# A change to a kernel

A Trainium2 kernel in Tile. Each change is traced through the code before it is run; then its result is given, and at the end why.

## The inputs

The reference program's inputs, by name, type and shape:

~~~text
x: float32 [8, 64, 64, 192]
L0_conv_W_in: float32 [768, 192]
L0_conv_conv_w: float32 [384, 1, 3, 3]
L0_conv_conv_b: float32 [384]
L0_conv_x_proj_weight: float32 [2, 70, 384]
L0_conv_A_logs: float32 [12]
L0_conv_Ds: float32 [12]
L0_conv_dt_bias: float32 [12]
L0_conv_init_states: float32 [12, 64, 32]
L0_conv_W_out: float32 [192, 384]
L0_conv_W1: float32 [768, 192]
L0_conv_b1: float32 [768]
L0_conv_W2: float32 [192, 768]
L0_conv_b2: float32 [192]
L1_conv_bn1_g: float32 [96]
L1_conv_bn1_b: float32 [96]
L1_conv_bn1_m: float32 [96]
L1_conv_bn1_v: float32 [96]
L1_conv_bn2_g: float32 [96]
L1_conv_bn2_b: float32 [96]
L1_conv_bn2_m: float32 [96]
L1_conv_bn2_v: float32 [96]
L1_conv_bn3_g: float32 [96]
L1_conv_bn3_b: float32 [96]
L1_conv_bn3_m: float32 [96]
L1_conv_bn3_v: float32 [96]
L1_conv_conv1_w: float32 [3, 3, 96, 96]
L1_conv_conv1_b: float32 [96]
L1_conv_conv2_w: float32 [3, 3, 96, 96]
L1_conv_conv2_b: float32 [96]
L1_conv_conv3_w: float32 [1, 1, 96, 96]
L1_conv_conv3_b: float32 [96]
L1_conv_ln_g: float32 [96]
L1_conv_ln_b: float32 [96]
L1_conv_in_proj_w: float32 [384, 96]
L1_conv_conv2d_w: float32 [3, 3, 1, 192]
L1_conv_conv2d_b: float32 [192]
L1_conv_x_proj_w: float32 [4, 38, 192]
L1_conv_dt_proj_w: float32 [4, 192, 6]
L1_conv_dt_proj_b: float32 [4, 192]
L1_conv_A_logs: float32 [4, 192, 16]
L1_conv_Ds: float32 [4, 192]
L1_conv_out_norm_g: float32 [192]
L1_conv_out_norm_b: float32 [192]
L1_conv_out_proj_w: float32 [96, 192]
~~~

## The kernel

This version passes the check below. Parts that the changes do not touch are left out, as marked.

~~~python
from contextlib import ExitStack
import concourse.bass as bass
import concourse.tile as tile
from concourse import mybir
from concourse.bass import ds
from concourse.masks import make_identity, make_upper_triangular
from concourse._compat import with_exitstack
F32 = mybir.dt.float32
BF16 = mybir.dt.bfloat16
AF = mybir.ActivationFunctionType
ALU = mybir.AluOpType
PSUM = bass.MemoryType.PSUM
DRAM = bass.MemoryType.DRAM
HH = WW = 64
L = HH * WW
PW = WW + 2
C = 192
CH = C // 2
NB = L // 512
RB = 512 // WW
TAPS = [(dy, dx) for dy in range(3) for dx in range(3)]
INNER0 = 384
NJ = INNER0 // 128
NH, HP, N0 = 6, 64, 32
# ... lines 25 to 30 stand in the diff
UD = 128 // NS
UN = 128 // UD
NXP = 4 * NS + 2 * RK
def reversed_free(ap):
    part, (step, n) = ap.ap
    return bass.AP(ap.tensor, ap.offset + (n - 1) * step, [list(part), [-step, n]])
def wh(ap):
    return ap.rearrange("p (h w) -> p w h", h=HH)
def wh_to_hw(ap):
    return ap.rearrange("p (w h) -> p h w", w=WW)
def bcast(ap, axis, n):
    ap = ap.unsqueeze(axis)
    shape = list(ap.shape)
    shape[axis] = n
    return ap.to_broadcast(shape)
def clear_border(nc, pad):
    nc.gpsimd.memset(pad[:, 0, :], 0.0)
    nc.gpsimd.memset(pad[:, PW - 1, :], 0.0)
    nc.gpsimd.memset(pad[:, 1 : PW - 1, 0:1], 0.0)
    nc.gpsimd.memset(pad[:, 1 : PW - 1, PW - 1 : PW], 0.0)
def softplus(nc, out, x, a, b):
    nc.vector.scalar_tensor_tensor(a, x, -1.0, x, ALU.mult, ALU.min)
    nc.scalar.activation(a, a, AF.Exp)
    nc.vector.tensor_scalar_add(b, a, 1.0)
    nc.vector.scalar_tensor_tensor(a, b, 1.0, a, ALU.subtract, ALU.subtract)
    nc.scalar.activation(b, b, AF.Ln)
    nc.vector.tensor_sub(b, b, a)
    nc.vector.scalar_tensor_tensor(out, x, 0.0, b, ALU.max, ALU.add)
def diagonals(nc, out, ident, w):
    for t in range(len(TAPS)):
        nc.vector.tensor_scalar_mul(out[:, t, :], ident, w[:, t : t + 1])
def layer0(tc, B, x, p, x1d):
# ... lines 63 to 89 stand in the diff
        make_upper_triangular(nc, tri, val=1.0, diag=True)
        after = cp.tile([128, 128], F32, tag="after", name="after")
        nc.gpsimd.memset(after, 1.0)
        nc.vector.tensor_sub(after, after, tri)
        ones = cp.tile([128, N0], F32, tag="ones", name="ones")
        nc.gpsimd.memset(ones, 1.0)
# ... lines 96 to 322 stand in the diff
        cp = top.enter_context(tc.tile_pool(name="c1", bufs=1))
        dp = top.enter_context(tc.tile_pool(name="d1", bufs=1, space=DRAM))
        def const(src, shape, tag):
            t = cp.tile(shape, F32, tag=tag, name=tag)
            nc.sync.dma_start(out=t, in_=src)
            return t
        k = {}
        for n in ("conv1_w", "conv2_w"):
            k[n] = p[n]
        k["conv3_w"] = const(p["conv3_w"], [CH, CH], "conv3_w")
        k["conv3_b"] = const(p["conv3_b"].unsqueeze(1), [CH, 1], "conv3_b")
        k["in_proj"] = const(p["in_proj"], [CH, 2 * DI], "in_proj")
        k["out_a"] = const(p["out_proj"][0:128], [128, CH], "out_a")
        k["out_b"] = const(p["out_proj"][128:DI], [DI - 128, CH], "out_b")
        k["xp"] = const(p["xp"].rearrange("g t p m -> p g t m"), [128, 2, 3, NXP], "xp")
        k["dtw"] = cp.tile([NXP, 2, 3, 128], F32, tag="dtw", name="dtw")
        nc.sync.dma_start(out=k["dtw"][4 * NS : NXP], in_=p["dtw"].rearrange("g r t m -> r g t m"))
        k["dtb"] = const(p["dtb"].rearrange("g t p -> p g t"), [128, 2, 3], "dtb")
        ds2 = const(p["ds"].rearrange("g t p -> p g t"), [128, 2, 3], "ds2")
        neg_a = const(p["a_logs"].rearrange("g t p u -> p g t u"), [128, 2, 3, UN], "neg_a")
        nc.scalar.activation(neg_a, neg_a, AF.Exp)
        nc.vector.tensor_scalar_mul(neg_a, neg_a, -1.0)
        k["neg_a"] = neg_a
        k["dsum"] = cp.tile([128, 3], F32, tag="dsum", name="dsum")
        nc.vector.tensor_add(k["dsum"], ds2[:, 0, :], ds2[:, 1, :])
        nc.vector.tensor_add(k["dsum"][:, 0:1], k["dsum"][:, 0:1], k["dsum"][:, 1:2])
        for n in ("ln_g", "ln_b"):
            k[n] = const(p[n].unsqueeze(1), [CH, 1], n)
        for n, rows in (("a", slice(0, 128)), ("b", slice(128, DI))):
            size = rows.stop - rows.start
            for v in ("out_norm_g", "out_norm_b"):
                k[v + n] = const(p[v][rows].unsqueeze(1), [size, 1], v + n)
        k["eps"] = cp.tile([128, 1], F32, tag="eps", name="eps")
        nc.gpsimd.memset(k["eps"], 1e-5)
        k["one"] = cp.tile([128, 1], F32, tag="one", name="one")
        nc.gpsimd.memset(k["one"], 1.0)
        k["minus"] = cp.tile([128, 1], F32, tag="minus", name="minus")
        nc.gpsimd.memset(k["minus"], -1.0)
        for i, bias in (("1", None), ("2", "conv1_b"), ("3", "conv2_b")):
            g, b, m, v = (const(p[f"bn{i}_{n}"].unsqueeze(1), [CH, 1], f"bn{i}_{n}") for n in "gbmv")
            nc.scalar.activation(v, v, AF.Sqrt, bias=k["eps"][:CH])
            nc.vector.reciprocal(v, v)
            nc.vector.tensor_mul(g, g, v)
            if bias is None:
                nc.vector.tensor_scalar_mul(m, m, -1.0)
            else:
                cb = const(p[bias].unsqueeze(1), [CH, 1], bias)
                nc.vector.tensor_sub(m, cb, m)
            nc.vector.tensor_mul(m, m, g)
            nc.vector.tensor_add(b, b, m)
            k["s" + i], k["t" + i] = g, b
        ident = cp.tile([128, 128], F32, tag="ident", name="ident")
        make_identity(nc, ident)
        k["ident"] = ident
        for n, size in (("m96", CH), ("m192", DI)):
            k[n] = cp.tile([128, 128], F32, tag=n, name=n)
            nc.gpsimd.memset(k[n], 1.0 / size)
        k["spread"] = cp.tile([96, 4, 128], BF16, tag="spread", name="spread")
        fold = cp.tile([128, 32], F32, tag="fold", name="fold")
        nc.vector.tensor_copy(fold, ident[:, 0:32])
        for r in range(1, 4):
            nc.vector.tensor_add(fold, fold, ident[:, 32 * r : 32 * (r + 1)])
        for j in range(4):
            nc.vector.tensor_copy(
                k["spread"][:, j, :].rearrange("p (n c) -> p n c", c=UD), bcast(fold[:96, UD * j : UD * (j + 1)], 1, NS)
            )
        col = cp.tile([128, UD], F32, tag="col", name="col")
        nc.vector.tensor_copy(col, ident[:, 0:UD])
        for n in range(1, NS):
            nc.vector.tensor_add(col, col, ident[:, UD * n : UD * (n + 1)])
        k["gather"] = cp.tile([128, 4, 32], F32, tag="gather", name="gather")
        nc.gpsimd.memset(k["gather"], 0.0)
        for j in range(4):
            nc.vector.tensor_copy(k["gather"][:, j, UD * j : UD * (j + 1)], col)
        k["dba"] = const(p["dw_b"][0:128].unsqueeze(1), [128, 1], "dba")
        k["dbb"] = cp.tile([128, 1], F32, tag="dbb", name="dbb")
        for half in range(2):
            nc.sync.dma_start(out=k["dbb"][half * 64 : (half + 1) * 64], in_=p["dw_b"][128:DI].unsqueeze(1))
        k["diag_a"] = dp.tile([128, 9, 128], F32, tag="diag_a", name="diag_a")
        k["diag_b"] = dp.tile([64, 9, 128], F32, tag="diag_b", name="diag_b")
        with tc.tile_pool(name="dw1", bufs=1) as tp:
# ... lines 404 to 407 left out
            da = tp.tile([128, 9, 128], F32, tag="da", name="da")
            diagonals(nc, da, ident, dwa)
            nc.sync.dma_start(out=k["diag_a"], in_=da)
            db = tp.tile([64, 9, 128], F32, tag="db", name="db")
            for half in range(2):
                diagonals(nc, db[:, :, half * 64 : (half + 1) * 64], ident[:64, :64], dwb)
            nc.sync.dma_start(out=k["diag_b"], in_=db)
        k["xn"] = dp.tile([CH, L], F32, tag="xn", name="xn")
        with tc.For_i(0, B, 1) as b:
            image1(tc, x1d[ds(b, 1)].rearrange("o c l -> (o c) l"), out[ds(b, 1)].rearrange("o g c l -> (o g) c l"), k)
def image1(tc, x1, out, k):
    nc = tc.nc
    short = x1.rearrange("(i g) l -> g i l", g=2)
    conv_branch(tc, x1[0:CH], short[0], out[0], k)
    with tc.tile_pool(name="u1", bufs=1) as up, tc.tile_pool(name="y1", bufs=1) as yp:
        u = [up.tile([128, L], F32, tag=f"u{t}", name=f"u{t}") for t in range(3)]
        scan_inputs(tc, x1[CH:C], u, k)
        y = [yp.tile([128, L], F32, tag=f"y{t}", name=f"y{t}") for t in range(2)]
        nc.scalar.activation(y[0], u[0], AF.Copy, scale=k["dsum"][:, 0:1])
        nc.scalar.activation(y[1], u[2], AF.Copy, scale=k["dsum"][:, 2:3])
        selective_scan(tc, u, y, k)
        scan_outputs(tc, y, short[1], out[1], k)
def conv_branch(tc, xl, short, out, k):
    nc = tc.nc
    def conv(ps, pad, w, r):
        for t, (dy, dx) in enumerate(TAPS):
            nc.tensor.matmul(
                ps.rearrange("p (h w) -> p h w", w=WW), lhsT=w[:, t, :],
                rhs=pad[:, r * RB + dy : (r + 1) * RB + dy, dx : dx + WW], start=t == 0, stop=t == 8,
            )
    def inner(pad, r, n=RB):
        return pad[:, 1 + r * RB : 1 + r * RB + n, 1 : 1 + WW]
    with (
        tc.tile_pool(name="pad1", bufs=1) as padp,
        tc.tile_pool(name="a1", bufs=3) as ap,
        tc.tile_pool(name="ps1a", bufs=2, space=PSUM) as pp,
    ):
        w1 = padp.tile([CH, 9, CH], F32, tag="w1", name="w1")
        nc.sync.dma_start(out=w1, in_=k["conv1_w"])
        w2 = padp.tile([CH, 9, CH], F32, tag="w2", name="w2")
        nc.sync.dma_start(out=w2, in_=k["conv2_w"])
        pa = padp.tile([CH, PW, PW], F32, tag="pa", name="pa")
        pb = padp.tile([CH, PW, PW], F32, tag="pb", name="pb")
        clear_border(nc, pa)
        clear_border(nc, pb)
        for q in range(4):
            xt = ap.tile([CH, L // 4], F32, tag="xt", name="xt")
            nc.sync.dma_start(out=xt, in_=xl[:, q * L // 4 : (q + 1) * L // 4])
            nc.scalar.activation(
                inner(pa, 2 * q, 2 * RB), xt.rearrange("p (h w) -> p h w", w=WW), AF.Identity, scale=k["s1"], bias=k["t1"]
            )
        for r in range(NB):
            ps = pp.tile([CH, 512], F32, tag="c1", name="ps_c1")
            conv(ps, pa, w1, r)
            nc.scalar.activation(
                inner(pb, r), ps.rearrange("p (h w) -> p h w", w=WW), AF.Relu, scale=k["s2"], bias=k["t2"]
            )
        for r in range(NB):
            cols = slice(r * 512, (r + 1) * 512)
            sh = ap.tile([CH, 512], F32, tag="sh", name="sh")
            nc.sync.dma_start(out=sh, in_=short[:, cols])
            ps = pp.tile([CH, 512], F32, tag="c2", name="ps_c2")
            conv(ps, pb, w2, r)
            y = ap.tile([CH, 512], F32, tag="y", name="y")
            nc.scalar.activation(y, ps, AF.Relu, scale=k["s3"], bias=k["t3"])
            ps = pp.tile([CH, 512], F32, tag="c3", name="ps_c3")
            nc.tensor.matmul(ps, lhsT=k["conv3_w"], rhs=y, start=True, stop=True)
            o = ap.tile([CH, 512], F32, tag="o", name="o")
            nc.scalar.activation(o, ps, AF.Relu, bias=k["conv3_b"])
            nc.vector.tensor_add(o, o, sh)
            nc.sync.dma_start(out=out[:, cols], in_=o)
def scan_inputs(tc, xr, u, k):
    nc = tc.nc
    with (
        tc.tile_pool(name="pad2", bufs=1) as padp,
        tc.tile_pool(name="b1", bufs=2) as bp,
        tc.tile_pool(name="ps1b", bufs=2, space=PSUM) as pp,
    ):
        pa = padp.tile([128, PW, PW], F32, tag="pa", name="pa")
        pb = padp.tile([DI - 128, PW, PW], F32, tag="pb", name="pb")
        diag_a = padp.tile([128, 9, 128], F32, tag="diag_a", name="diag_a")
        nc.sync.dma_start(out=diag_a, in_=k["diag_a"])
        diag_b = padp.tile([64, 9, 128], F32, tag="diag_b", name="diag_b")
        nc.sync.dma_start(out=diag_b, in_=k["diag_b"])
        clear_border(nc, pa)
        clear_border(nc, pb)
        for r in range(NB):
            cols = slice(r * 512, (r + 1) * 512)
            xt = bp.tile([CH, 512], F32, tag="xt", name="xt", bufs=3)
            nc.sync.dma_start(out=xt, in_=xr[:, cols])
            xn = normalized(nc, bp, pp, [xt], [k["m96"][:CH, :CH]], k)[0]
            nc.vector.tensor_scalar(xn, xn, k["ln_g"], k["ln_b"], ALU.mult, ALU.add)
            nc.scalar.dma_start(out=k["xn"][:, cols], in_=xn)
            for pad, c0, c1 in ((pa, 0, 128), (pb, 128, DI)):
                ps = pp.tile([128, 512], F32, tag="in", name="ps_in")
                nc.tensor.matmul(ps[: c1 - c0], lhsT=k["in_proj"][:, c0:c1], rhs=xn, start=True, stop=True)
                nc.vector.tensor_copy(
                    pad[:, 1 + r * RB : 1 + (r + 1) * RB, 1 : 1 + WW],
                    ps[: c1 - c0].rearrange("p (h w) -> p h w", w=WW),
                )
        for r in range(NB):
            cols, rows = slice(r * 512, (r + 1) * 512), slice(r * RB, (r + 1) * RB)
            for pad, diag in ((pa, diag_a), (pb, diag_b)):
                ps = pp.tile([128, 512], F32, tag="cv", name="ps_cv")
                psv = ps.rearrange("p (h w) -> p h w", w=WW)
                for t, (dy, dx) in enumerate(TAPS):
                    nc.tensor.matmul(
                        psv, lhsT=diag[:, t, :], rhs=pad[:, r * RB + dy : (r + 1) * RB + dy, dx : dx + WW],
                        start=t == 0, stop=t == 8,
                    )
                if pad is pa:
                    nc.scalar.activation(u[0][:, cols], ps, AF.Silu, bias=k["dba"])
                    nc.scalar.activation(wh_to_hw(u[1])[:, rows, :], psv, AF.Silu, bias=k["dba"])
                else:
                    lo, hi = slice(0, 64), slice(64, 128)
                    nc.scalar.activation(u[2][lo, cols], ps[lo], AF.Silu, bias=k["dbb"][lo])
                    nc.scalar.activation(wh_to_hw(u[2][hi])[:, rows, :], psv[hi], AF.Silu, bias=k["dbb"][hi])
def normalized(nc, sb, pp, xs, means, k):
    n = max(x.shape[0] for x in xs)
    ps = pp.tile([128, 512], F32, tag="mean", name="ps_mean")
    for i, (x, m) in enumerate(zip(xs, means)):
        nc.tensor.matmul(ps[:n], lhsT=m, rhs=x, start=i == 0, stop=i == len(xs) - 1)
    outs, squares = [], []
    for i, x in enumerate(xs):
        o = sb.tile([x.shape[0], 512], F32, tag=f"nrm{i}", name=f"nrm{i}")
        nc.vector.tensor_sub(o, x, ps[: x.shape[0]])
        s = sb.tile([x.shape[0], 512], F32, tag=f"sq{i}", name=f"sq{i}")
        nc.scalar.activation(s, o, AF.Square)
        outs.append(o)
        squares.append(s)
    ps = pp.tile([128, 512], F32, tag="mean", name="ps_var")
    for i, (x, m) in enumerate(zip(squares, means)):
        nc.tensor.matmul(ps[:n], lhsT=m, rhs=x, start=i == 0, stop=i == len(xs) - 1)
    rstd = sb.tile([n, 512], F32, tag="rstd", name="rstd")
    nc.scalar.activation(rstd, ps[:n], AF.Sqrt, bias=k["eps"][:n])
    nc.vector.reciprocal(rstd, rstd)
    for o in outs:
        nc.vector.tensor_mul(o, o, rstd[: o.shape[0]])
    return outs
def selective_scan(tc, u, y, k):
# ... lines 548 to 550 left out
    halves = [slice(q * 512, (q + 1) * 512) for q in range(LC // 512)]
    steps = [(0, s) for s in range(L // LC)] + [(1, s) for s in reversed(range(L // LC))]
    tiles = [(m, t) for m in range(len(steps)) for t in (0, 2, 1)]
    places = [(j, 2 * half + r) for half in range(2) for j in range(4) for r in range(2)]
# ... lines 555 to 557 left out
    def repeated(rows, inner):
        n = rows.shape[0]
        row, col = [list(d) for d in rows.ap]
        dims = [row, [0, 128 // n]] if inner else [[0, 128 // n], row]
        return bass.AP(rows.tensor, rows.offset, dims + [col])
    with (
        tc.tile_pool(name="w1", bufs=1) as wp,
        tc.tile_pool(name="n1", bufs=2) as np_,
        tc.tile_pool(name="carry", bufs=2) as cp,
        tc.tile_pool(name="dr1", bufs=2, space=DRAM) as dp,
        tc.tile_pool(name="ps1w", bufs=2, space=PSUM) as pw,
        tc.tile_pool(name="ps1y", bufs=1, space=PSUM) as py,
        tc.tile_pool(name="ps1n", bufs=2, space=PSUM) as pn,
    ):
        rows_of, bc_of, delta_of, du_of, carries, accs = {}, {}, {}, {}, {}, {}
        dAs, dBs, hcs = {}, {}, {}
        def project(m):
            g, s = steps[m]
            lo = s * LC
            rows = wp.tile([NXP, LC], F32, tag="rows", name="rows")
            for here in halves:
                ps = pn.tile([128, 512], F32, tag="n", name="ps_xp")
                for t in range(3):
                    pin(nc.tensor.matmul(
                        ps[:NXP], lhsT=k["xp"][:, g, t, :], rhs=u[t][:, lo + here.start : lo + here.stop],
                        start=t == 0, stop=t == 2,
                    ))
                pin(nc.scalar.copy(rows[:, here], ps[:NXP]))
                yield
            bcd = dp.tile([4 * NS, LC], F32, tag="bcd", name="bcd")
            pin(nc.sync.dma_start(out=bcd, in_=rows[0 : 4 * NS]))
            rows_of[m] = rows, bcd
            yield
        def lay(m, e):
            got = []
            for i in range(2):
                t = wp.tile([128, LC], F32, tag=f"bc{i}{e}", name=f"bc{i}{e}")
                at = NS * (2 * i + e)
# ... lines 596 to 598 left out
        def prepare(n):
            m, t = tiles[n]
            g, s = steps[m]
            rows = rows_of[m][0]
            bias = k["dtb"][:, g, t : t + 1]
# ... lines 604 to 687 left out
        def collect(n):
# ... lines 689 to 691 left out
            if t == 1:
                yv, av = wh(y[0])[:, lo // HH : (lo + LC) // HH, :], acc.rearrange("p (w h) -> p w h", h=HH)
            else:
                yv, av = y[t // 2][:, lo : lo + LC], acc
# ... lines 696 to 712 left out
        for q in range(U + BEHIND):
            n, at = divmod(q, UN)
# ... lines 715 to 739 left out
def scan_outputs(tc, y, short, out, k):
    nc = tc.nc
    with (
        tc.tile_pool(name="e1", bufs=2) as ep,
        tc.tile_pool(name="ps1e", bufs=2, space=PSUM) as pp,
    ):
        for r in range(NB):
            cols, rows = slice(r * 512, (r + 1) * 512), slice(r * RB, (r + 1) * RB)
# ... lines 748 to 770 left out
def vision_mamba_pair_kernel(ctx: ExitStack, tc: tile.TileContext, x: bass.AP, p0: dict, p1: dict, out: bass.AP):
    B = x.shape[0]
    scratch = ctx.enter_context(tc.tile_pool(name="x1", bufs=1, space=DRAM))
    x1 = scratch.tile([B, C, L], F32, tag="x1", name="x1")
# ... lines 775 to 792 left out
def _layer1_arrays(np, g):
    same = [f"bn{i}_{n}" for i in (1, 2, 3) for n in "gbmv"]
# ... lines 795 to 806 left out
    d["ds"], d["dtb"] = tiles(g("Ds")), tiles(g("dt_proj_b"))
    a = tiles(g("A_logs")).reshape(2, 3, UN, UD, NS)
    d["a_logs"] = a.transpose(0, 1, 4, 3, 2).reshape(2, 3, 128, UN)
    xp = np.zeros((2, 3, 128, NXP), g("x_proj_w").dtype)
# ... lines 811 to 827 left out
def kernel(**inputs):
# ... lines 829 to 834 left out
    B = given["x"].shape[0]
# ... lines 836 to 843 left out
        return nc.dram_tensor(name, a.shape, _mybir.dt.from_np(a.dtype), kind="ExternalInput").ap()
# ... lines 845 to 852 left out
~~~

## The check

Each version is built for the chip and then run in the instruction-level simulator with its race detector on. The run must end, and the outputs must be finite and agree with the reference within bounds. A version can fail by a data race, a semaphore race, a deadlock, NaN or inf, wrong values, a read of memory that it has not written, or a refusal by the build. The simulator fills memory that was never written with NaN and refuses most reads of bytes that still belong to an earlier tile. Tile gives a tile its slot at its first write; tiles of one tag take their slots in the order in which the code first writes them, while other ready work may be reordered; a deadlock over slots is found when the kernel is built.

## Change 1, to the kernel above

~~~diff
--- before.py
+++ after.py
@@ -25,6 +25,7 @@
 Q = 128
 NC = L // Q
 GC = 8
+NP0 = 2 * N0 + NH
 HID = 4 * C
 DI, NS, RK = 192, 16, 6
 LC = 1024
@@ -63,27 +64,30 @@
     nc = tc.nc
     with ExitStack() as top:
         cp = top.enter_context(tc.tile_pool(name="c0", bufs=1))
+        dp = top.enter_context(tc.tile_pool(name="d0", bufs=1, space=DRAM))
         def const(src, shape, tag):
             t = cp.tile(shape, F32, tag=tag, name=tag)
             nc.sync.dma_start(out=t, in_=src)
             return t
-        w_in = const(p["w_in"].rearrange("(a p) m -> p a m", p=CH), [CH, 2, 2 * INNER0], "w_in")
+        k = {}
+        k["w_in"] = const(p["w_in"].rearrange("(a p) m -> p a m", p=CH), [CH, 2, 2 * INNER0], "w_in")
         cw = const(p["cw"].rearrange("(j p) t -> p j t", p=128), [128, NJ, 9], "cw")
-        cb = const(p["cb"].rearrange("(j p) -> p j", p=128), [128, NJ], "cb")
-        xp = const(p["xp"].rearrange("(j p) k m -> p j k m", p=128), [128, NJ, 2, 2 * N0 + NH], "xp")
-        w_out = const(p["w_out"].rearrange("(j p) m -> p j m", p=128), [128, NJ, C], "w_out")
-        w1 = const(p["w1"].rearrange("(a p) m -> p a m", p=CH), [CH, 2, HID], "w1")
-        b1 = const(p["b1"].rearrange("(f p) -> p f", p=128), [128, HID // 128], "b1")
-        w2 = const(p["w2"].rearrange("(f p) m -> p f m", p=128), [128, HID // 128, C], "w2")
-        b2 = const(p["b2"].rearrange("(a p) -> p a", p=CH), [CH, 2], "b2")
-        h0 = const(p["h0"], [2 * N0, NH * HP], "h0")
+        k["cb"] = const(p["cb"].rearrange("(j p) -> p j", p=128), [128, NJ], "cb")
+        k["xp"] = const(p["xp"].rearrange("(j p) k m -> p j k m", p=128), [128, NJ, 2, NP0], "xp")
+        k["w_out"] = const(p["w_out"].rearrange("(j p) m -> p j m", p=128), [128, NJ, C], "w_out")
+        k["w1"] = const(p["w1"].rearrange("(a p) m -> p a m", p=CH), [CH, 2, HID], "w1")
+        k["b1"] = const(p["b1"].rearrange("(f p) -> p f", p=128), [128, HID // 128], "b1")
+        k["w2"] = const(p["w2"].rearrange("(f p) m -> p f m", p=128), [128, HID // 128, C], "w2")
+        k["b2"] = const(p["b2"].rearrange("(a p) -> p a", p=CH), [CH, 2], "b2")
+        k["h0"] = const(p["h0"], [2 * N0, NH * HP], "h0")
         neg_a = const(p["a_logs"].partition_broadcast(128), [128, 2 * NH], "neg_a")
-        dtb = const(p["dt_bias"].partition_broadcast(128), [128, 2 * NH], "dtb")
-        dk = const(p["ds"].rearrange("k (j p) -> p k j", p=128), [128, 2, NJ], "dk")
+        k["dtb"] = const(p["dt_bias"].partition_broadcast(128), [128, 2 * NH], "dtb")
+        skip = const(p["ds"].partition_broadcast(128), [128, 2, INNER0], "skip")
         nc.scalar.activation(neg_a, neg_a, AF.Exp)
         nc.vector.tensor_scalar_mul(neg_a, neg_a, -1.0)
-        dsum = cp.tile([128, NJ], F32, tag="dsum", name="dsum")
-        nc.vector.tensor_add(dsum, dk[:, 0, :], dk[:, 1, :])
+        k["neg_a"] = neg_a
+        nc.vector.tensor_add(skip[:, 0, :], skip[:, 0, :], skip[:, 1, :])
+        k["skip"] = skip[:, 0, :]
         ident = cp.tile([128, 128], F32, tag="ident", name="ident")
         make_identity(nc, ident)
         tri = cp.tile([128, 128], F32, tag="tri", name="tri")
@@ -96,227 +100,255 @@
         diag = cp.tile([128, NJ, 9, 128], F32, tag="diag", name="diag")
         for j in range(NJ):
             diagonals(nc, diag[:, j], ident, cw[:, j, :])
-        k = {
-            "w_in": w_in, "cb": cb, "xp": xp, "w_out": w_out, "w1": w1, "b1": b1, "w2": w2, "b2": b2, "h0": h0,
-            "neg_a": neg_a, "dtb": dtb, "dsum": dsum, "ident": ident, "tri": tri, "after": after, "ones": ones,
-            "diag": diag,
-        }
+        k.update(ident=ident, tri=tri, after=after, ones=ones, diag=diag)
+        k["xrows"] = dp.tile([L, INNER0], F32, tag="xrows", name="xrows")
+        k["prows"] = dp.tile([L, 2, NP0], F32, tag="prows", name="prows")
+        k["yrows"] = [dp.tile([L, INNER0], F32, tag=f"yrows{d}", name=f"yrows{d}") for d in range(2)]
         with tc.For_i(0, B, 1) as b:
             image0(tc, x[ds(b, 1)].rearrange("o c l -> (o c) l"), x1d[ds(b, 1)].rearrange("o c l -> (o c) l"), k)
 def image0(tc, x, x1, k):
-    nc = tc.nc
-    w_in, diag, cb = k["w_in"], k["diag"], k["cb"]
-    with tc.tile_pool(name="xc0", bufs=1) as xcp, tc.tile_pool(name="y0", bufs=1) as yp:
-        xc = xcp.tile([128, NJ, L], F32, tag="xc", name="xc")
-        with (
-            tc.tile_pool(name="xt0", bufs=1) as xtp,
-            tc.tile_pool(name="pad0", bufs=2) as padp,
-            tc.tile_pool(name="ps0a", bufs=4, space=PSUM) as pp,
-        ):
-            xt = xtp.tile([CH, 2, L], F32, tag="xt", name="xt")
+    with tc.tile_pool(name="ps0", bufs=8, space=PSUM) as pp:
+        conv0(tc, pp, x, k)
+        ssd(tc, pp, k)
+        mlp0(tc, pp, x, x1, k)
+def token_rows(rows, d, c, n):
+    width = 1
+    for v in rows.shape[1:]:
+        width *= v
+    out = []
+    for half in range(2):
+        if d == 0:
+            at, step, chunk = c * Q + half * Q // 2, 1, Q
+        else:
+            at, step, chunk = c * Q // HH + half, WW, Q // HH
+        out.append((at * width, [[step * width, Q // 2], [chunk * width, n]]))
+    return out
+def conv0(tc, pp, x, k):
+    nc = tc.nc
+    with tc.tile_pool(name="pad0", bufs=1) as padp, tc.tile_pool(name="v0", bufs=2) as vp:
+        pads = [[padp.tile([128, RB + 2, PW], F32, tag=f"pad{j}{i}", name=f"pad{j}{i}") for i in range(2)] for j in range(NJ)]
+        for j in range(NJ):
+            for i in range(2):
+                nc.gpsimd.memset(pads[j][i], 0.0)
+        def project(r):
+            xt = vp.tile([CH, 2, 512], F32, tag="xt", name="xt", bufs=3)
+            nc.sync.dma_start(out=xt, in_=x[:, r * 512 : (r + 1) * 512].rearrange("(a p) l -> p a l", p=CH))
+            for j in range(NJ):
+                ps = pp.tile([128, 512], F32, tag="n", name="ps_in")
+                for a in range(2):
+                    nc.tensor.matmul(
+                        ps, lhsT=k["w_in"][:, a, j * 128 : (j + 1) * 128], rhs=xt[:, a, :], start=a == 0, stop=a == 1
+                    )
+                psv = ps.rearrange("p (h w) -> p h w", w=WW)
+                nc.vector.tensor_copy(pads[j][r % 2][:, 1 : 1 + RB, 1 : 1 + WW], psv)
+                if r > 0:
+                    nc.vector.tensor_copy(pads[j][(r - 1) % 2][:, 1 + RB, 1 : 1 + WW], psv[:, 0, :])
+        def convolve(r):
+            xc = vp.tile([128, NJ, 512], F32, tag="xc", name="xc")
+            for j in range(NJ):
+                pad = pads[j][r % 2]
+                if r == NB - 1:
+                    nc.gpsimd.memset(pad[:, 1 + RB, :], 0.0)
+                ps = pp.tile([128, 512], F32, tag="n", name="ps_cv")
+                for t, (dy, dx) in enumerate(TAPS):
+                    nc.tensor.matmul(
+                        ps.rearrange("p (h w) -> p h w", w=WW), lhsT=k["diag"][:, j, t, :],
+                        rhs=pad[:, dy : dy + RB, dx : dx + WW], start=t == 0, stop=t == 8,
+                    )
+                nc.scalar.activation(xc[:, j, :], ps, AF.Silu, bias=k["cb"][:, j : j + 1])
+                if r + 1 < NB:
+                    nc.gpsimd.tensor_copy(pads[j][(r + 1) % 2][:, 0, 1 : 1 + WW], pad[:, RB, 1 : 1 + WW])
+            return xc
+        def turn(r, xc):
+            xo = vp.tile([128, 4, INNER0], F32, tag="xo", name="xo")
+            po = vp.tile([128, 4, 2, NP0], F32, tag="po", name="po")
             for q in range(4):
-                cols = slice(q * L // 4, (q + 1) * L // 4)
-                nc.sync.dma_start(out=xt[:, :, cols], in_=x[:, cols].rearrange("(a p) l -> p a l", p=CH))
-            for j in range(NJ):
-                pad = padp.tile([128, PW, PW], F32, tag="pad", name="pad")
-                clear_border(nc, pad)
-                for r in range(NB):
-                    ps = pp.tile([128, 512], F32, tag="in", name="ps_in")
-                    for a in range(2):
-                        nc.tensor.matmul(
-                            ps, lhsT=w_in[:, a, j * 128 : (j + 1) * 128], rhs=xt[:, a, r * 512 : (r + 1) * 512],
-                            start=a == 0, stop=a == 1,
-                        )
-                    nc.vector.tensor_copy(
-                        pad[:, 1 + r * RB : 1 + (r + 1) * RB, 1 : 1 + WW], ps.rearrange("p (h w) -> p h w", w=WW)
-                    )
-                for r in range(NB):
-                    ps = pp.tile([128, 512], F32, tag="cv", name="ps_cv")
-                    for t, (dy, dx) in enumerate(TAPS):
-                        nc.tensor.matmul(
-                            ps.rearrange("p (h w) -> p h w", w=WW), lhsT=diag[:, j, t, :],
-                            rhs=pad[:, r * RB + dy : (r + 1) * RB + dy, dx : dx + WW],
-                            start=t == 0, stop=t == 8,
-                        )
-                    nc.scalar.activation(xc[:, j, r * 512 : (r + 1) * 512], ps, AF.Silu, bias=cb[:, j : j + 1])
-        y = yp.tile([128, NJ, L], F32, tag="y", name="y")
-        for j in range(NJ):
-            nc.scalar.activation(y[:, j, :], xc[:, j, :], AF.Copy, scale=k["dsum"][:, j : j + 1])
-        ssd(tc, xc, y, k)
-        with (
-            tc.tile_pool(name="m0", bufs=2) as mp,
-            tc.tile_pool(name="ps0c", bufs=8, space=PSUM) as pp,
-        ):
-            for r in range(NB):
-                cols = slice(r * 512, (r + 1) * 512)
-                xt = mp.tile([CH, 2, 512], F32, tag="xt", name="xt", bufs=3)
-                nc.sync.dma_start(out=xt, in_=x[:, cols].rearrange("(a p) l -> p a l", p=CH))
+                here = slice(q * 128, (q + 1) * 128)
+                ps = pp.tile([128, INNER0], F32, tag="n", name="ps_x")
                 for j in range(NJ):
-                    ps = pp.tile([128, 512], F32, tag="ps", name="ps_z")
-                    for a in range(2):
-                        nc.tensor.matmul(
-                            ps, lhsT=w_in[:, a, INNER0 + j * 128 : INNER0 + (j + 1) * 128], rhs=xt[:, a, :],
-                            start=a == 0, stop=a == 1,
-                        )
-                    zs = mp.tile([128, 512], F32, tag="zs", name="zs")
-                    nc.scalar.activation(zs, ps, AF.Silu)
-                    nc.vector.tensor_mul(y[:, j, cols], y[:, j, cols], zs)
-                o = mp.tile([CH, 2, 512], F32, tag="o", name="o")
-                for m in range(2):
-                    ps = pp.tile([128, 512], F32, tag="ps", name="ps_o")
-                    for j in range(NJ):
-                        nc.tensor.matmul(
-                            ps[:CH], lhsT=k["w_out"][:, j, m * CH : (m + 1) * CH], rhs=y[:, j, cols],
-                            start=j == 0, stop=j == NJ - 1,
-                        )
-                    nc.vector.tensor_add(o[:, m, :], ps[:CH], xt[:, m, :])
-                NF = HID // 128
-                h1 = mp.tile([128, NF, 512], F32, tag="h1", name="h1")
-                for f in range(NF):
-                    ps = pp.tile([128, 512], F32, tag="ps", name="ps_h")
-                    for a in range(2):
-                        nc.tensor.matmul(
-                            ps, lhsT=k["w1"][:, a, f * 128 : (f + 1) * 128], rhs=o[:, a, :], start=a == 0, stop=a == 1
-                        )
-                    nc.scalar.activation(h1[:, f, :], ps, AF.Silu, bias=k["b1"][:, f : f + 1])
-                for m in range(2):
-                    ps = pp.tile([128, 512], F32, tag="ps", name="ps_m")
-                    for f in range(NF):
-                        nc.tensor.matmul(
-                            ps[:CH], lhsT=k["w2"][:, f, m * CH : (m + 1) * CH], rhs=h1[:, f, :],
-                            start=f == 0, stop=f == NF - 1,
-                        )
-                    nc.vector.scalar_tensor_tensor(
-                        o[:, m, :], ps[:CH], k["b2"][:, m : m + 1], o[:, m, :], ALU.add, ALU.add
-                    )
-                nc.sync.dma_start(out=x1[:, cols].rearrange("(a p) l -> p a l", p=CH), in_=o)
-def ssd(tc, xc, y, k):
-    nc = tc.nc
-    xp, ident, tri = k["xp"], k["ident"], k["tri"]
+                    nc.tensor.transpose(ps[:, j * 128 : (j + 1) * 128], xc[:, j, here], k["ident"])
+                nc.scalar.copy(xo[:, q, :], ps)
+                ps = pp.tile([128, 2, NP0], F32, tag="n", name="ps_p")
+                for j in range(NJ):
+                    nc.tensor.matmul(ps, lhsT=xc[:, j, here], rhs=k["xp"][:, j], start=j == 0, stop=j == NJ - 1)
+                nc.vector.tensor_copy(po[:, q], ps)
+            rows = slice(r * 512, (r + 1) * 512)
+            nc.sync.dma_start(out=k["xrows"][rows].rearrange("(q p) c -> p q c", p=128), in_=xo)
+            nc.sync.dma_start(out=k["prows"][rows].rearrange("(q p) k m -> p q (k m)", p=128), in_=po.rearrange("p q k m -> p q (k m)"))
+        project(0)
+        for r in range(NB):
+            if r + 1 < NB:
+                project(r + 1)
+            turn(r, convolve(r))
+def ssd(tc, pp, k):
+    nc = tc.nc
+    ident, tri = k["ident"], k["tri"]
     K2 = 2 * NH
-    def tokens(ap, d, c):
-        if d == 0:
-            return ap[:, c * Q : (c + 1) * Q]
-        return wh(ap)[:, c * Q // HH : (c + 1) * Q // HH, :]
-    def split(ap, d):
-        return ap if d == 0 else ap.rearrange("p (w h) -> p w h", h=HH)
-    with (
-        tc.tile_pool(name="g0", bufs=1) as gp,
-        tc.tile_pool(name="s0", bufs=2) as sp,
-        tc.tile_pool(name="ps0w", bufs=2, space=PSUM) as pw,
-        tc.tile_pool(name="ps0n", bufs=4, space=PSUM) as pn,
-    ):
+    def half(t, i):
+        return t[i * Q // 2 : (i + 1) * Q // 2]
+    with tc.tile_pool(name="g0", bufs=2) as gp, tc.tile_pool(name="s0", bufs=2) as sp:
         H = sp.tile([2 * N0, NH, HP], F32, tag="H", name="H")
         nc.scalar.copy(H, k["h0"].rearrange("n (h p) -> n h p", p=HP))
         for g in range(NC // GC):
-            xg = gp.tile([128, NJ, GC * Q], F32, tag="xg", name="xg")
-            for j in range(NJ):
-                w0 = g * GC * Q // HH
-                nc.scalar.copy(xg[:, j, :].rearrange("p (w h) -> p w h", h=HH), wh(xc[:, j, :])[:, w0 : w0 + GC * Q // HH, :])
-            def inputs(j, d, ci):
-                if d == 0:
-                    return xc[:, j, (g * GC + ci) * Q : (g * GC + ci + 1) * Q]
-                return xg[:, j, ci * Q : (ci + 1) * Q]
-            bt = gp.tile([128, GC, 2, N0], F32, tag="bt", name="bt")
-            ct = gp.tile([128, GC, 2, N0], F32, tag="ct", name="ct")
+            pg = gp.tile([128, GC, 2, NP0], F32, tag="pg", name="pg")
+            for d in range(2):
+                for i, (at, dims) in enumerate(token_rows(k["prows"], d, g * GC, GC)):
+                    src = bass.AP(k["prows"].tensor, k["prows"].offset + at + d * NP0, dims + [[1, NP0]])
+                    nc.sync.dma_start(out=half(pg, i)[:, :, d, :], in_=src)
+            both = gp.tile([128, GC, 2, 2, N0], F32, tag="both", name="both")
+            for i in range(2):
+                nc.scalar.copy(both[:, :, i], pg[:, :, :, i * N0 : (i + 1) * N0])
             dt = gp.tile([128, GC, K2], F32, tag="dt", name="dt")
-            for c2 in range(0, GC, 2):
-                ps = pn.tile([128, 2, 2, 2 * N0 + NH], F32, tag="n", name="ps_p")
-                for ci in range(2):
-                    for d in range(2):
-                        for j in range(NJ):
-                            nc.tensor.matmul(
-                                ps[:, ci, d, :], lhsT=inputs(j, d, c2 + ci), rhs=xp[:, j, d, :],
-                                start=j == 0, stop=j == NJ - 1,
-                            )
-                nc.scalar.copy(bt[:, c2 : c2 + 2], ps[:, :, :, 0:N0])
-                nc.scalar.copy(ct[:, c2 : c2 + 2], ps[:, :, :, N0 : 2 * N0])
-                nc.vector.tensor_add(
-                    dt[:, c2 : c2 + 2, :].rearrange("p c (d h) -> p c d h", d=2), ps[:, :, :, 2 * N0 :],
-                    bcast(k["dtb"].rearrange("p (d h) -> p d h", d=2), 1, 2),
-                )
             ta = gp.tile([128, GC * K2], F32, tag="ta", name="ta")
             tb = gp.tile([128, GC * K2], F32, tag="tb", name="tb")
+            nc.vector.tensor_add(
+                dt.rearrange("p c (d h) -> p c d h", d=2), pg[:, :, :, 2 * N0 :],
+                bcast(k["dtb"].rearrange("p (d h) -> p d h", d=2), 1, GC),
+            )
             dtf = dt.rearrange("p c k -> p (c k)")
             softplus(nc, dtf, dtf, ta, tb)
             da = gp.tile([128, GC, K2], F32, tag="da", name="da")
             nc.vector.tensor_mul(da, dt, bcast(k["neg_a"], 1, GC))
-            bT = gp.tile([2 * N0, GC, Q], F32, tag="bT", name="bT")
-            cT = gp.tile([2 * N0, GC, Q], F32, tag="cT", name="cT")
-            for src, dst in ((bt, bT), (ct, cT)):
-                for c4 in range(0, GC, 4):
-                    ps = pn.tile([2 * N0, 4, Q], F32, tag="n", name="ps_t")
-                    for ci in range(4):
-                        nc.tensor.transpose(ps[:, ci, :], src[:, c4 + ci].rearrange("p d n -> p (d n)"), ident)
-                    nc.scalar.copy(dst[:, c4 : c4 + 4, :], ps)
+            daf = da.rearrange("p c k -> p (c k)")
+            upto = gp.tile([128, GC, K2], F32, tag="upto", name="upto")
+            toend = gp.tile([128, GC, K2], F32, tag="toend", name="toend")
+            for out, w in ((upto, tri), (toend, k["after"])):
+                ps = pp.tile([128, GC * K2], F32, tag="n", name="ps_u")
+                nc.tensor.matmul(ps, lhsT=w, rhs=daf, start=True, stop=True)
+                nc.scalar.activation(out.rearrange("p c k -> p (c k)"), ps, AF.Exp)
+            nc.vector.tensor_mul(toend, toend, dt)
+            over = gp.tile([2 * N0, GC, NH], F32, tag="over", name="over")
+            ps = pp.tile([2 * N0, GC, NH], F32, tag="n", name="ps_o")
+            for d in range(2):
+                nc.tensor.matmul(
+                    ps[d * N0 : (d + 1) * N0], lhsT=k["ones"], rhs=da[:, :, d * NH : (d + 1) * NH], start=True, stop=True
+                )
+            nc.scalar.activation(over, ps, AF.Exp)
             for ci in range(GC):
                 c = g * GC + ci
+                X = sp.tile([128, 2, NH, HP], F32, tag="X", name="X", bufs=3)
+                for d in range(2):
+                    for i, (at, dims) in enumerate(token_rows(k["xrows"], d, c, 1)):
+                        src = bass.AP(k["xrows"].tensor, k["xrows"].offset + at, [dims[0], [1, INNER0]])
+                        nc.sync.dma_start(out=half(X, i)[:, d].rearrange("p h c -> p (h c)"), in_=src)
                 R = sp.tile([128, K2, Q], F32, tag="R", name="R")
                 nc.gpsimd.tensor_mul(R, bcast(tri, 1, K2), bcast(da[:, ci, :], 2, Q))
                 M = sp.tile([128, K2, Q], F32, tag="M", name="M")
+                for u in range(4):
+                    three = slice(3 * u, 3 * u + 3)
+                    ps = pp.tile([128, 3 * Q], F32, tag="n", name="ps_d")
+                    nc.tensor.matmul(
+                        ps, lhsT=k["after"], rhs=R[:, three, :].rearrange("p k t -> p (k t)"), start=True, stop=True
+                    )
+                    nc.scalar.activation(M[:, three, :].rearrange("p k t -> p (k t)"), ps, AF.Exp)
+                ps = pp.tile([2 * N0, 2, Q], F32, tag="n", name="ps_t")
+                for i in range(2):
+                    nc.tensor.transpose(ps[:, i, :], both[:, ci, i].rearrange("p d n -> p (d n)"), ident)
+                bc = sp.tile([2 * N0, 2, Q], F32, tag="bc", name="bc")
+                nc.scalar.copy(bc, ps)
+                ps = pp.tile([128, 2, Q], F32, tag="n", name="ps_g")
                 for d in range(2):
-                    ps = pw.tile([128, 2, 512], F32, tag="w", name="ps_d")
-                    for u in range(2):
-                        k0 = d * NH + u * 3
-                        nc.tensor.matmul(
-                            ps[:, u, : 3 * Q], lhsT=k["after"], rhs=R[:, k0 : k0 + 3, :].rearrange("p k t -> p (k t)"),
-                            start=True, stop=True,
-                        )
-                    nc.scalar.activation(
-                        M[:, d * NH : (d + 1) * NH, :].rearrange("p (u k) t -> p u (k t)", u=2), ps[:, :, : 3 * Q], AF.Exp
-                    )
-                ps = pw.tile([128, 2, 512], F32, tag="w", name="ps_e")
-                for d in range(2):
-                    for u in range(2):
-                        k0 = d * NH + u * 3
-                        nc.tensor.matmul(
-                            ps[d * N0 : (d + 1) * N0, u, : 3 * Q], lhsT=k["ones"],
-                            rhs=R[:, k0 : k0 + 3, :].rearrange("p k t -> p (k t)"), start=True, stop=True,
-                        )
-                E = sp.tile([2 * N0, NH, Q], F32, tag="E", name="E")
-                nc.scalar.activation(
-                    E.rearrange("p (u k) t -> p u (k t)", u=2), ps[: 2 * N0, :, : 3 * Q], AF.Exp
-                )
-                dec = sp.tile([2 * N0, NH], F32, tag="dec", name="dec")
-                nc.vector.tensor_copy(dec, E[:, :, Q - 1])
-                nc.vector.tensor_mul(E, E, bcast(cT[:, ci, :], 1, NH))
-                dtx = sp.tile([128, 2, NH, HP], F32, tag="dtx", name="dtx")
-                xw = sp.tile([128, 2, NH, HP], F32, tag="xw", name="xw", bufs=1)
+                    nd = slice(d * N0, (d + 1) * N0)
+                    nc.tensor.matmul(ps[:, d, :], lhsT=bc[nd, 0, :], rhs=bc[nd, 1, :], start=True, stop=True)
+                G = sp.tile([128, 2, Q], F32, tag="G", name="G")
+                nc.vector.tensor_mul(G, ps, bcast(tri, 1, 2))
                 for d in range(2):
                     kd = slice(d * NH, (d + 1) * NH)
-                    ps = pn.tile([128, NH, HP], F32, tag="n", name="ps_x")
-                    for j in range(NJ):
-                        nc.tensor.transpose(
-                            ps[:, 2 * j : 2 * j + 2, :].rearrange("p h c -> p (h c)"), inputs(j, d, ci), ident
-                        )
-                    nc.vector.tensor_mul(dtx[:, d], ps, bcast(dt[:, ci, kd], 2, HP))
-                    nc.vector.tensor_mul(xw[:, d], dtx[:, d], bcast(M[:, kd, Q - 1], 2, HP))
-                    ps = pn.tile([128, Q], F32, tag="n", name="ps_g")
-                    nd = slice(d * N0, (d + 1) * N0)
-                    nc.tensor.matmul(ps, lhsT=bT[nd, ci, :], rhs=cT[nd, ci, :], start=True, stop=True)
-                    G = sp.tile([128, Q], F32, tag="G", name="G")
-                    nc.vector.tensor_mul(G, ps, tri)
-                    nc.vector.tensor_mul(M[:, kd, :], M[:, kd, :], bcast(G, 1, NH))
+                    nc.vector.tensor_mul(M[:, kd, :], M[:, kd, :], bcast(G[:, d, :], 1, NH))
+                dtx = sp.tile([128, 2, NH, HP], F32, tag="dtx", name="dtx")
+                xw = sp.tile([128, 2, NH, HP], F32, tag="xw", name="xw")
+                heads = "p d h c -> p (d h) c"
+                nc.vector.tensor_mul(dtx.rearrange(heads), X.rearrange(heads), bcast(dt[:, ci, :], 2, HP))
+                nc.vector.tensor_mul(xw.rearrange(heads), X.rearrange(heads), bcast(toend[:, ci, :], 2, HP))
+                yo = sp.tile([128, 2, NH, HP], F32, tag="yo", name="yo")
                 for d in range(2):
                     nd = slice(d * N0, (d + 1) * N0)
-                    ps = pn.tile([128, NJ, Q], F32, tag="n", name="ps_y")
-                    for h in range(NH):
-                        out = ps[(h % 2) * HP : (h % 2 + 1) * HP, h // 2, :]
-                        nc.tensor.matmul(out, lhsT=dtx[:, d, h, :], rhs=M[:, d * NH + h, :], start=True, stop=False)
-                        nc.tensor.matmul(out, lhsT=H[nd, h, :], rhs=E[nd, h, :], start=False, stop=True)
-                    for j in range(NJ):
-                        yv = tokens(y[:, j, :], d, c)
-                        nc.vector.tensor_add(yv, split(ps[:, j, :], d), yv)
-                ps = pn.tile([2 * N0, NH, HP], F32, tag="n", name="ps_h")
+                    kd = slice(d * NH, (d + 1) * NH)
+                    ps = pp.tile([128, NH, HP], F32, tag="n", name="ps_h")
+                    nc.tensor.matmul(
+                        ps.rearrange("p h c -> p (h c)"), lhsT=bc[nd, 1, :],
+                        rhs=H[nd].rearrange("p h c -> p (h c)"), start=True, stop=True,
+                    )
+                    nc.vector.tensor_mul(yo[:, d], ps, bcast(upto[:, ci, kd], 2, HP))
+                ps = pp.tile([2 * N0, NH, HP], F32, tag="n", name="ps_s")
                 for d in range(2):
                     nc.tensor.matmul(
-                        ps[d * N0 : (d + 1) * N0].rearrange("p h c -> p (h c)"), lhsT=bt[:, ci, d, :],
+                        ps[d * N0 : (d + 1) * N0].rearrange("p h c -> p (h c)"), lhsT=pg[:, ci, d, 0:N0],
                         rhs=xw[:, d].rearrange("p h c -> p (h c)"), start=True, stop=True,
                     )
                 Hn = sp.tile([2 * N0, NH, HP], F32, tag="H", name="Hn")
-                nc.vector.tensor_mul(Hn, H, bcast(dec, 2, HP))
+                nc.vector.tensor_mul(Hn, H, bcast(over[:, ci, :], 2, HP))
                 nc.vector.tensor_add(Hn, ps, Hn)
                 H = Hn
+                for d in range(2):
+                    ps = pp.tile([128, NH, HP], F32, tag="n", name="ps_y")
+                    for h in range(NH):
+                        nc.tensor.matmul(ps[:, h, :], lhsT=M[:, d * NH + h, :], rhs=dtx[:, d, h, :], start=True, stop=True)
+                    nc.vector.tensor_add(yo[:, d], ps, yo[:, d])
+                    y = k["yrows"][d]
+                    for i, (at, dims) in enumerate(token_rows(y, d, c, 1)):
+                        dst = bass.AP(y.tensor, y.offset + at, [dims[0], [1, INNER0]])
+                        nc.sync.dma_start(out=dst, in_=half(yo, i)[:, d].rearrange("p h c -> p (h c)"))
+def mlp0(tc, pp, x, x1, k):
+    nc = tc.nc
+    NF = HID // 128
+    with tc.tile_pool(name="m0", bufs=2) as mp:
+        for r in range(NB):
+            cols = slice(r * 512, (r + 1) * 512)
+            xt = mp.tile([CH, 2, 512], F32, tag="xt", name="xt", bufs=3)
+            nc.sync.dma_start(out=xt, in_=x[:, cols].rearrange("(a p) l -> p a l", p=CH))
+            rows = []
+            for src, tag in ((k["yrows"][0], "ya"), (k["yrows"][1], "yb"), (k["xrows"], "yc")):
+                t = mp.tile([128, 4, INNER0], F32, tag=tag, name=tag)
+                nc.sync.dma_start(out=t, in_=src[cols].rearrange("(q p) c -> p q c", p=128))
+                rows.append(t)
+            y, yb, yc = rows
+            nc.gpsimd.tensor_mul(yc, yc, bcast(k["skip"], 1, 4))
+            nc.vector.tensor_add(y, y, yb)
+            nc.vector.tensor_add(y, y, yc)
+            for q in range(4):
+                ps = pp.tile([128, INNER0], F32, tag="n", name="ps_z")
+                for a in range(2):
+                    nc.tensor.matmul(
+                        ps, lhsT=xt[:, a, q * 128 : (q + 1) * 128], rhs=k["w_in"][:, a, INNER0:], start=a == 0, stop=a == 1
+                    )
+                zs = mp.tile([128, INNER0], F32, tag="zs", name="zs")
+                nc.scalar.activation(zs, ps, AF.Silu)
+                nc.vector.tensor_mul(y[:, q, :], y[:, q, :], zs)
+            gT = mp.tile([128, NJ, 512], F32, tag="gT", name="gT")
+            for j in range(NJ):
+                ps = pp.tile([128, 4, 128], F32, tag="n", name="ps_t")
+                for q in range(4):
+                    nc.tensor.transpose(ps[:, q, :], y[:, q, j * 128 : (j + 1) * 128], k["ident"])
+                nc.scalar.copy(gT[:, j, :], ps.rearrange("p q t -> p (q t)"))
+            o = mp.tile([CH, 2, 512], F32, tag="o", name="o")
+            for m in range(2):
+                ps = pp.tile([128, 512], F32, tag="n", name="ps_o")
+                for j in range(NJ):
+                    nc.tensor.matmul(
+                        ps[:CH], lhsT=k["w_out"][:, j, m * CH : (m + 1) * CH], rhs=gT[:, j, :],
+                        start=j == 0, stop=j == NJ - 1,
+                    )
+                nc.vector.tensor_add(o[:, m, :], ps[:CH], xt[:, m, :])
+            h1 = mp.tile([128, NF, 512], F32, tag="h1", name="h1")
+            for f in range(NF):
+                ps = pp.tile([128, 512], F32, tag="n", name="ps_h")
+                for a in range(2):
+                    nc.tensor.matmul(
+                        ps, lhsT=k["w1"][:, a, f * 128 : (f + 1) * 128], rhs=o[:, a, :], start=a == 0, stop=a == 1
+                    )
+                nc.scalar.activation(h1[:, f, :], ps, AF.Silu, bias=k["b1"][:, f : f + 1])
+            for m in range(2):
+                ps = pp.tile([128, 512], F32, tag="n", name="ps_m")
+                for f in range(NF):
+                    nc.tensor.matmul(
+                        ps[:CH], lhsT=k["w2"][:, f, m * CH : (m + 1) * CH], rhs=h1[:, f, :],
+                        start=f == 0, stop=f == NF - 1,
+                    )
+                nc.vector.scalar_tensor_tensor(
+                    o[:, m, :], ps[:CH], k["b2"][:, m : m + 1], o[:, m, :], ALU.add, ALU.add
+                )
+            nc.sync.dma_start(out=x1[:, cols].rearrange("(a p) l -> p a l", p=CH), in_=o)
 def layer1(tc, B, x1d, p, out):
     nc = tc.nc
     with ExitStack() as top:
~~~

### Trace

1. Hunks in order.
- Adds `NP0 = 2*32+6 = 70`.
- `layer0`: DRAM pool `d0`; constants move into `k`; `dk`/`dsum` give way to `skip` [128,2,384], with `k["skip"] = skip[:, 0, :]`.
- DRAM tiles `xrows` [4096,384], `prows` [4096,2,70], `yrows0/1`.
- `image0`: one PSUM pool `ps0`, bufs=8, single tag `n`.
- `token_rows`: hand-built DRAM patterns.
- `conv0`: six rolling pads [128,10,66], `project`, `convolve`, `turn`.
- `ssd`: token-major, with `pg`, `both`, `upto`, `toend`, `over`, `X`, `bc`, `G`, `yo`; `ps_g` becomes one [128,2,128] tile for both d.
- `mlp0`: reloads rows, gates, transposes, MLP.

2. PSUM sizes. `ps_in`, `ps_cv`, `ps_o`, `ps_h`, `ps_m` and mlp's `ps_t` hold 512 fp32 = 2 KiB. `ps_x`, `ps_d`, `ps_z`, `ps_s`, `ps_y` hold 384, `ps_p` 140, `ps_u` 96, `ps_g` 256. Each fits one bank, and 8 slots take the 8 banks. Each tile is read directly after its matmuls, so no tile holds a slot while waiting on a later one.

3. SBUF per partition. Constants: `w_in` 6144, `w_out` 2304, `w1` 6144, `w2` 4608, `diag` 13824, `skip` 3072, `xp` 1680, `h0` 1536, small ones about 2000; about 41 KiB. `conv0`: pads 6×2640, `xt` 3×4096, `xc` 2×6144, `xo` 2×6144, `po` 2×2240; about 57 KiB. `ssd`: `g0` about 2×11 KiB; `R`, `M` 12 KiB each, `X` 9, `dtx`, `xw`, `yo` 6 each, `H` 3, `bc`, `G` 2 each; about 80 KiB. `mlp0`: 12+36+3+12+8+24 = 95 KiB. All are far below 208 KiB.

4. Do the rolling pads carry the right halo rows? Order: `project(0)`, `project(1)`, `convolve(0)`, `project(2)`, `convolve(1)`.
- r=0: pad0 rows 1..8 come from `project(0)`, row 9 from `project(1)` via `psv[:, 0, :]`, row 0 from the memset. Then `pad[:, RB]` (image row 7) goes to pad1 row 0.
- r=1: `project(2)` overwrites pad0 rows 1..8 after `convolve(0)` has read them, and writes pad1 row 9. `convolve(1)` copies pad1 row 8 (image row 15) to pad0 row 0.
- r=7: pad1 row 9 still holds image row 48, written by `project(6)`; `memset(pad[:, 1 + RB, :], 0.0)` clears it.
- Columns 0 and 65 are written only by memsets. The pool reopens per image and the memsets run again, so pad0 row 0 is zero for every image.

5. `turn`. Three fp32 transposes fill disjoint columns of `ps_x`; nothing accumulates there. `ps_p` uses `lhsT=xc[:, j, here]`, `rhs=k["xp"][:, j]` [128,2,70], summed over j, giving token-major B, C, dt for both directions. Token `r*512+q*128+p` matches `"(q p) c -> p q c"`.

6. `token_rows`. d=0: row `c*128 + half*64 + p`, chunk step 128 rows. d=1: token i of chunk c in column order has w = 2c + i//64 and h = i%64, so the row is h*64+w. The code gives `at = 2c+half`, partition step 64 rows, chunk step 2 rows, which agrees. Last chunk c=31, half 1: row 63*64+63 = 4095, in bounds. For `prows` the width is 140 and the offset `d*NP0` picks the direction. Every row of `yrows[d]` is written once over c=0..31, before `mlp0` reads it, and the patterns keep the tile's tensor, so the dependency is tracked.

7. The scan algebra. `tri[s,t]=1` for s≤t, `after[s',s]=1` for s'>s.
- `upto[t] = exp(sum over s≤t of da)` equals the old `E`, now applied per token after `C^T H`.
- `toend[s] = exp(sum over s'>s)` times `dt` equals the old `M[:, kd, Q-1]*dt`.
- `over` equals the old `dec`.
- `ps_y`: `lhsT=M[:, k, :]` [s,t], `rhs=dtx[:, d, h, :]` [s,c] gives y[t,c]. Each matmul has `start=True, stop=True` on its own 64 columns; later starts clear bits, not data.
- `ps_d` with u=0..3 covers k=0..11. `H` is read by `ps_h` before `H = Hn`; two slots suffice, as `Hn` reads only the previous one.

8. `ps_o` and `ps_s` in `ssd`: two matmuls into one bank at partitions 0..31 and 32..63. Their operands (`ones`, `da`, `pg`, `xw`) start at partition 0 with K=128, so these are column tiles of one row group on different quadrants. The Trainium skill, PSUM — Partial Sum Buffer, allows different column tiles in one bank together.

9. Does `ps_g` put two row tiles into one bank? The lines:
`ps = pp.tile([128, 2, Q], F32, tag="n", name="ps_g")`
`nc.tensor.matmul(ps[:, d, :], lhsT=bc[nd, 0, :], rhs=bc[nd, 1, :], start=True, stop=True)`
- d=0: operands at partitions 0..31, K=32, row tile 0, output bytes 0..511 on all 128 partitions.
- d=1: operands at partitions 32..63, row tile 32, output bytes 512..1023 of the same bank, same four quadrants.
The Trainium skill, TensorE: Matmul & The Clock Gate, states that matmuls in distinct row groups run concurrently, starting a few ns apart. The PSUM page states that two TensorE writes from different row tiles of one tiling mode into one bank and quadrant collide, with error 1004 from 4 columns up; here there are 128. The two matmuls are adjacent on TensorE, write disjoint bytes, and both depend only on `nc.scalar.copy(bc, ps)`. Tile gives two TensorE instructions queue order only, so no wait lies between them. The removed code allocated `ps_g` inside the d loop, one tile and one bank per row tile; that separation went with the removed block. The conflict occurs at g=0, ci=0 and in every chunk after.

10. `ps_h` in `ssd` also uses `bc[nd, 1, :]` and `H[nd]` at row tiles 0 and 32, but `pp.tile(..., name="ps_h")` stands inside the d loop, so each gets its own bank.

11. Engine legality. The GpSimd operands in `conv0`, `ssd` and `mlp0` (`pads`, `R`, `tri`, `da`, `yc`, `skip`) are all SBUF. VectorE instructions take at most one PSUM input each; their SBUF inputs start at partition 0. SBUF sides of the DMAs step partitions in dim 0 only (`half(...)`).

12. `skip` and `mlp0`. `p["ds"]` was read as `"k (j p)"`, so it is [2,384], and the broadcast gives [128,2,384]; the sum matches the old `dsum` per channel. The host lines that build `p` are left out. `zs` is token-major silu(z), `gT` returns to channel-major, and the rest repeats the old MLP on `gT`.

13. Weighing. Space, bounds, first writes and arithmetic close. The one fault is in step 9, present on every schedule since the two `ps_g` matmuls are neighbours with no wait. The forecast is a PSUM bank conflict reported in the first chunk of `ssd`.

Verdict before the run: it fails with a data race (chance of passing: 17 in 100).

### Result

The version failed with a data race.

~~~text
PsumBankConflict: PSUM bank conflict (core 0): PE WRITE(ps_g_1023) and the earlier PE WRITE(ps_g_1023) both use PSUM bank 0, partitions 0-31, and nothing orders them: the earlier instruction is PE instruction #467 and engine PE is only synchronized with PE instructions through #466. PSUM collision: two Tensor Engine matmuls from different row tiles (stationary operands at SBUF partitions 0 and 32, tiling mode 32x128) write the same PSUM bank quadrant (partitions 0-127 and 0-127) without ordering. The PE array runs different row tiles of one tiling mode concurrently; on trn2 this is NRT error 1004 (PSUM_COLLISION) at 4 or more fp32 columns per matmul and silently wrong sums at 1-2 columns.
Prior Instruction I-1024 :  PE Matmult wait:S[Activation_49]>=70 out=[dt.float32@ps_g_1023_set:[[256, 128], [1, 128]]] in=[dt.float32@bc_1021_set+128:[[256, 32], [1, 128]], dt.float32@bc_1021_set:[[256, 32], [1, 128]]] start_tensor_calc=True stop_tensor_calc=True tile_size=(32, 128) tile_position=(0, 0) 
Current Instruction I-1025 :  PE Matmult out=[dt.float32@ps_g_1023_set+128:[[256, 128], [1, 128]]] in=[dt.float32@bc_1021_set+8320:[[256, 32], [1, 128]], dt.float32@bc_1021_set+8192:[[256, 32], [1, 128]]] start_tensor_calc=True stop_tensor_calc=True tile_size=(32, 128) tile_position=(32, 0)  update:S[PE_49]+=2
~~~

## Trying a fix

Step 9 of the trace found this fault. `ps_g_1023` is the shared `ps_g` tile in bank 0; I-1024 and I-1025 are its d=0 and d=1 matmuls, at tile positions (0, 0) and (32, 0). Each row tile needs its own PSUM tile, as `ps_h` already has.

~~~diff
--- before.py
+++ after.py
@@ -247,10 +247,10 @@
                 bc = sp.tile([2 * N0, 2, Q], F32, tag="bc", name="bc")
                 nc.scalar.copy(bc, ps)
-                ps = pp.tile([128, 2, Q], F32, tag="n", name="ps_g")
+                G = sp.tile([128, 2, Q], F32, tag="G", name="G")
                 for d in range(2):
                     nd = slice(d * N0, (d + 1) * N0)
-                    nc.tensor.matmul(ps[:, d, :], lhsT=bc[nd, 0, :], rhs=bc[nd, 1, :], start=True, stop=True)
-                G = sp.tile([128, 2, Q], F32, tag="G", name="G")
-                nc.vector.tensor_mul(G, ps, bcast(tri, 1, 2))
+                    ps = pp.tile([128, Q], F32, tag="n", name="ps_g")
+                    nc.tensor.matmul(ps, lhsT=bc[nd, 0, :], rhs=bc[nd, 1, :], start=True, stop=True)
+                    nc.vector.tensor_mul(G[:, d, :], ps, tri)
                 for d in range(2):
                     kd = slice(d * NH, (d + 1) * NH)
~~~

The two `ps_g` tiles occupy different banks while both are live, and a reused slot waits for the multiply that read it. `G` keeps its shape and values. Each chunk takes one more of the eight slots in turn, and each tile is read directly after its matmul, so no slot deadlock follows. The operands of `ps_s` and `ps_o` all start at partition 0. What remains is a second fault that the early stop hid, in later chunks or `mlp0`. Chance of passing: 88 in 100.

The patched version passed the check.

The pass confirms that the `ps_g` collision is gone, that eight slots suffice and that the outputs agree with the reference; the patched version was not run on a chip. The patch cures the fault by placement: no wait is added between the two matmuls. It gives up the single multiply into `G`, now two [128,128] ones, and takes one more PSUM tile per chunk. The rest of the change stays.

## Why change 1 failed

The rule comes from the Trainium skill, PSUM — Partial Sum Buffer: matmuls of different row tiles must not write one bank and quadrant at the same time, and disjoint columns do not help. Before the change, `ps_g` was allocated inside the d loop, and two live tiles never share a bank. A chip would be harmed too: the page gives error 1004 from 4 columns up, and these matmuls write 128.

The trace in hindsight. Step 9 decided it, and it holds. Step 2's 512 for `ps_o` and `ps_h` fits the tiles of `mlp0` only: in `ssd` they hold 48 and 384, and its `ps_t`, which the step leaves out, holds 256. Each still fits one bank.

Step 3's "small ones about 2000" was recounted: `ident`, `tri`, `after` (1536), `ones` (128), `cw` (108), `cb`, `b1`, `b2` (44), `neg_a`, `dtb` (96) make 1912, which stands. Its `g0` tiles make 11072 bytes per buffer, so "about 2×11 KiB" stands too. Two of its sums are slightly off: the constants make 41224 bytes, 40.3 KiB rather than 41, and `conv0` makes 57184 bytes, 55.8 KiB rather than 57; its conclusion that space suffices is unchanged.

Step 12 rested on left-out host lines for `p["ds"]`, and step 7 assumed the orientation of `make_upper_triangular`, whose body is not printed. The patched version keeps both unchanged and passed, which settles them in the simulator.

To carry over. When a change merges per-iteration PSUM tiles into one tile, check the start partitions of each matmul's operands: K=32 slices at partitions 0 and 32 are different row tiles; where they run in one tiling mode and their outputs fall in the same quadrants they need separate banks, or a wait or an explicit drain between them, even for disjoint columns.
